# A change to a kernel

A Trainium2 kernel in raw Bass. Each change is traced through the code before it is run; then its result is given, and at the end why.

## The inputs

From the reference program:

~~~python
kernel_name = 'mk_decoder_postln_d1_seqx_r8_a095b8'
~~~

The reference program's inputs, by name, type and shape:

~~~text
x: float32 [4, 512, 128]
ctx_1024: float32 [4, 77, 128]
L0_attn_Wq: float32 [128, 128]
L0_attn_bq: float32 [128]
L0_attn_Wk: float32 [128, 128]
L0_attn_bk: float32 [128]
L0_attn_Wv: float32 [128, 128]
L0_attn_bv: float32 [128]
L0_attn_Wpos: float32 [128, 128]
L0_attn_Wf: float32 [128, 128]
L0_attn_bf: float32 [128]
L0_attn_u: float32 [16, 8]
L0_attn_v: float32 [16, 8]
L0_attn_gamma: float32 [128]
L0_attn_beta: float32 [128]
L0_xattn_wq: float32 [128, 128]
L0_xattn_wk: float32 [128, 128]
L0_xattn_wv: float32 [128, 128]
L0_xattn_wo: float32 [128, 128]
L0_xattn_bo: float32 [128]
L0_ffn_Wg: float32 [128, 8]
L0_ffn_bg: float32 [8]
L0_ffn_W1: float32 [8, 128, 512]
L0_ffn_b1: float32 [8, 512]
L0_ffn_W2: float32 [8, 512, 128]
L0_ffn_b2: float32 [8, 128]
~~~

## The kernel

This version passes the check below. Parts that the changes do not touch are left out, as marked.

~~~python
from contextlib import ExitStack
import numpy as np
import concourse.bass as bass
from concourse import mybir
F32 = mybir.dt.float32
F32R = mybir.dt.float32r
ALU = mybir.AluOpType
ACT = mybir.ActivationFunctionType
AX_X = mybir.AxisListType.X
P = 128
B, S, D = 4, 512, 128
H, HD = 16, 8
NT = B * S // P
QB = S // P
HG = 4
BAND = 32
M2 = 77
E = 8
HID = 4 * D
EPS = 1e-5
PASSES = (0, 0), (0, 1), (1, 0)
SCALE = float(D) ** -0.5
SCALE2 = float(HD) ** -0.5
ITS = B * HG
UNITS = 4 * QB
WST = 2 * P + 4
LAG = 3
ROW = S + 1
RUNS = 32
RUN_ROWS = S // RUNS
RUN_PITCH = 8752
RING = 5
NEGS = 5
HUGE = 3.4028234663852886e38
def first(p):
    return isinstance(p, int) and p == 0
def decoder_kernel(nc, t, out):
    with ExitStack() as ctx:
        def sb(name, shape, dt=F32):
            return ctx.enter_context(nc.sbuf_tensor(name, shape, dt))
        def sem(name):
            return ctx.enter_context(nc.semaphore(name))
        ident = sb("ident", [P, P])
        epsc = sb("epsc", [P, 1])
        attn = sb("attn", [P, NT, D])
        psum = ctx.enter_context(nc.psum_tensor("psum", [P, 8, 512], F32))
        xr = sb("xr", [P, NT, D])
        c = {"ctx": sb("c_ctx", [M2, B, D]), "wf": sb("c_wf", [P, D]), "bf": sb("c_bf", [P, D]),
             "bo": sb("c_bo", [P, D]), "wq2": sb("c_wq2", [P, HG, P]), "wk2": sb("c_wk2", [P, HG, P]),
             "wv2": sb("c_wv2", [P, D]), "wo2": sb("c_wo2", [P, D]), "negc": sb("c_negc", [P, 6])}
        c_loaded = sem("cross_inputs_loaded")
        self_attention(nc, t, ident, epsc, attn, psum, xr, c, c_loaded)
        with ExitStack() as late:
            def lsb(name, shape, dt=F32):
                return late.enter_context(nc.sbuf_tensor(name, shape, dt))
            x2T = lsb("x2T", [P, B * S])
            x2Th = lsb("x2Th", [P, B * S], F32R)
            x2Tl = lsb("x2Tl", [P, B * S], F32R)
            q2s = lsb("q2s", [P, B, HG, S], F32R)
# ... lines 60 to 65 stand in the diff
    return bands.rearrange("p j (w a) c -> p j w a c", a=2)[:, :, :, a, (HD + 1) * a:BAND]
def place(n):
    it, k = n // UNITS, n % UNITS
    return it, k, k // QB, k % QB
def self_attention(nc, t, ident, epsc, attn, psum, xr, c, c_loaded):
    with ExitStack() as ctx:
        def sb(name, shape, dt=F32):
            return ctx.enter_context(nc.sbuf_tensor(name, shape, dt))
        def sem(name):
            return ctx.enter_context(nc.semaphore(name))
        flat = nc.dram_tensor("bd_rows", (3, 4, (RUNS + 1) * RUN_PITCH), F32).ap()
        padded = flat.rearrange("i h (g w) -> i h g w", g=RUNS + 1)
        xnT = sb("xnT", [P, B * S])
        v_all = sb("v_all", [P, NT, D])
        wst = sb("wst", [P, HG, WST])
        bias = sb("bias", [P, HG, 3])
        biasm = sb("biasm", [P, HG, 3])
        lom = sb("lom", [P, 2])
        pos = sb("pos", [P, HG, S], F32R)
        staged = sb("staged", [P, 4, QB, ROW])
        x = xr
        st = sb("ln_st", [P, NT, 6])
        mv = sb("ln_mv", [P, NT, 2])
        rstd = sb("ln_rstd", [P, NT])
        gb = sb("gb", [P, 2])
        wv = sb("wv", [P, P])
        bvb = sb("bvb", [P, P])
        x_in = [sem(f"a_x_loaded{q}") for q in range(B)]
        id_in = sem("a_ident_loaded")
        pos_in = sem("a_positions_loaded")
        v_in = sem("a_values_loaded")
        w_in = sem("a_stack_weights_loaded")
        ss = sem("a_sums")
        stat = sem("a_stats")
        sq = sem("a_sqrt")
        rs = sem("a_rstd")
        xhs = sem("a_xhat_first")
        xhp = sem("a_xhat_others")
        tp = sem("a_transposed")
        xe = sem("a_xnT")
        vp = sem("a_v_psum")
        ve = sem("a_v")
        pp = sem("a_pos_psum")
        ph = sem("a_pos_high")
        pl = sem("a_pos_done")
        bs = sem("a_bias")
        epsm = sem("a_eps")
        warm = sem("a_warm")
        padz = sem("a_pad_zero")
        hi = sb("hi", [P, 2, S], F32R)
        qvs = sb("qvs", [P, 2, S], F32R)
        qus = sb("qus", [P, 3, S], F32R)
        ks = sb("ks", [P, 2, S], F32R)
        ksz = sb("ksz", [P, 2, 4, S], F32R)
        bd = sb("bd", [P, RING, QB, S])
        xh = bd[:, 4, :, :].rearrange("p r (a d) -> p (r a) d", d=D)
        posh = bd[:, 3, :, :].bitcast(F32R)
        wposc = bd[:, 2, 0, :].rearrange("p (g r) -> p g r", g=HG)
        peT = bd[:, 2, 1, :]
        neg = sb("neg", [P, NEGS, S])
        nmax = sb("nmax", [P, NEGS])
        probT = sb("probT", [P, 2, 4, QB, P])
        vz = sb("vz", [P, 2, QB, 4, BAND])
        oT = sb("oT", [P, 2, P])
        rinv = sb("rinv", [P, 2, 8])
        psA = [psum[:, k, :] for k in range(2)]
        psT = [psum[:, 2 + k, :] for k in range(2)]
        psD = psum[:, 4:6, :]
        psG = psum[:, 6, :]
        psO = psum[:, 7, :]
        s_proj = sem("s_projected")
        s_high = sem("s_high")
        s_stk = sem("s_stacked")
# ... lines 139 to 183 left out
        def shifted(h):
            skew = RUN_PITCH - RUN_ROWS
            return flat[h // 4 % 3, h % 4, RUN_PITCH + S:RUN_PITCH + S + RUNS * skew].rearrange("(g w) -> g w", g=RUNS)[
                :, 0:RUN_ROWS * S].rearrange("g (p c) -> g p c", c=QB * S)
        with nc.Block() as block:
# ... lines 189 to 239 left out
            def _(pool):
# ... lines 241 to 251 left out
                def shift(n):
                    pool.wait_ge(s_neg, n + 1)
                    pool.tensor_scalar(neg[:, n % NEGS, :], neg[:, n % NEGS, :],
                                       nmax[:, n % NEGS:n % NEGS + 1], None,
                                       ALU.subtract).then_inc(s_sub, 1)
# ... lines 257 to 277 left out
                for i in range(QB, NT):
                    pool.tensor_scalar(xh[:, i, :], x[:, i, :], mv[:, i, 0:1], rstd[:, i:i + 1],
                                       ALU.subtract, ALU.mult).then_inc(xhp, 1)
# ... lines 281 to 297 left out
            def _(act):
# ... lines 299 to 327 left out
                def rows_T(q):
                    act.wait_ge(tp, q + 1)
                    act.activation(xnT[:, q * S:(q + 1) * S].rearrange("e (p t) -> e t p", t=QB),
# ... lines 331 to 380 left out
            def _(v):
                def stack(m, kind, it, bank=psG):
# ... lines 383 to 385 left out
                    v.scalar_tensor_tensor(stack_of(kind, it), as_stack(kind, bank),
                                           bias[:, it % HG, kind:kind + 1],
                                           as_stack(kind, hi[:, m % 2, :].bitcast(F32)), ALU.add,
                                           ALU.subtract).then_inc(s_stk, 1)
# ... lines 390 to 405 left out
                def shift(n):
                    v.wait_ge(s_neg, n + 1)
                    v.tensor_scalar(neg[:, n % NEGS, :], neg[:, n % NEGS, :], nmax[:, n % NEGS:n % NEGS + 1], None,
                                    ALU.subtract).then_inc(s_sub_even, 1)
# ... lines 410 to 427 left out
                def pos_low(g):
                    v.wait_ge(ph, g + 1)
                    v.tensor_tensor(pos[:, g, :], psA[POS_BANK[g]], posh[:, g, :].bitcast(F32),
                                    ALU.subtract).then_inc(pl, 1)
# ... lines 432 to 448 left out
                for i in range(QB):
                    v.tensor_scalar(xh[:, i, :], x[:, i, :], mv[:, i, 0:1], rstd[:, i:i + 1],
                                    ALU.subtract, ALU.mult).then_inc(xhs, 1)
# ... lines 452 to 504 left out
            def _(pe):
                def project(kind, it, bank=psG, used=None):
# ... lines 507 to 511 left out
                    pe.matmul(bank, wst[:, g, half], xnT[:, S * b:S * b + S], start=True,
# ... lines 513 to 648 left out
def cross_attention(nc, t, ident, epsc, attn, xr, c, x2T, x2Th, x2Tl, x1, q2s, w, psum):
    with ExitStack() as ctx:
        def sb(name, shape, dt=F32):
            return ctx.enter_context(nc.sbuf_tensor(name, shape, dt))
        T = QB
        wide = sb("attT", [P, B, S])
# ... lines 655 to 661 left out
        q2h = sb("q2h", [P, 2, S], F32R)
# ... lines 663 to 684 left out
        with nc.Block() as block:
# ... lines 686 to 691 left out
            def _(pool):
                pool.memset(v2z[:], 0.0).then_inc(s["zeroed"], 1)
                pool.memset(v2o[:, :, :, HD:HD + 1], 1.0).then_inc(s["zeroed"], 1)
                def bring_q(b, k):
                    pool.wait_ge(s["zeroed"], 2)
                    if k >= 2 or not first(b):
                        pool.wait_ge(s["score"], CU * b + 2 * k - 2)
                    pool.tensor_copy(q2w[:, k % 2, :, :], q2s[:, bass.ds(b, 1), :, k * P:(k + 1) * P]
                                     .rearrange("p a g i -> p (a g) i")).then_inc(s["q_tile"], 1)
                def bring_v(b, k):
                    pool.wait_ge(s["zeroed"], 2)
                    if k >= 2 or not first(b):
# ... lines 704 to 737 left out
            def _(act):
# ... lines 739 to 801 left out
                def evac(b, u):
                    if u >= 2 or not first(b):
# ... lines 804 to 809 left out
                def out_T(b, k):
                    act.wait_ge(s["pv"], CU * b + 2 * k + 2)
                    if k >= 2 or not first(b):
# ... lines 813 to 820 left out
                def slot(b, u):
                    if u >= 2 or not first(b):
                        exp(b, u)
                    finish(b, u)
                    if u < CLEAD and not first(b):
# ... lines 826 to 842 left out
                def x2_T(b):
                    act.wait_ge(s["x2T_ps"], b + 1)
                    act.activation(x2T[:, S * b:S * b + S], psum[:, 4 + b, :], ACT.Copy).then_inc(s["x2T"], 1)
                    act.activation(x2Th[:, S * b:S * b + S], psum[:, 4 + b, :], ACT.Copy).then_inc(s["x2T_high"], 1)
                def first_gelu(ch):
                    if ch == 0:
# ... lines 849 to 851 left out
                    act.wait_ge(w.hidden_ps, ch + 1)
                    act.activation(w.hf[:, ch, :], psum[:, ch, :], ACT.Gelu_apprx_tanh,
                                   bias=w.b1[:, 0, ch:ch + 1]).then_inc(w.gelu, 1)
                    act.activation(w.hh[:, 0, ch, :], psum[:, ch, :], ACT.Gelu_apprx_tanh,
                                   bias=w.b1[:, 0, ch:ch + 1]).then_inc(w.gelu_high, 1)
# ... lines 857 to 876 left out
            def _(v):
# ... lines 878 to 891 left out
                def normalise(tiles, dst, sq, inv, done, n=1):
# ... lines 893 to 896 left out
                    for i in tiles:
                        v.tensor_scalar(dst[:, i, :], y[:, i, :], mv[:, i, 0:1], rstd[:, i:i + 1],
                                        ALU.subtract, ALU.mult).then_inc(done, 1)
# ... lines 900 to 904 left out
                def query_stack(n):
                    v.wait_ge(s["q_high"], n + 1)
                    v.scalar_tensor_tensor(q2s[:, n // HG, n % HG, :], psum[:, 4 + n % HG, :], SCALE2,
# ... lines 908 to 911 left out
                def shift(b, u):
# ... lines 913 to 916 left out
                    if u >= 4 or not first(b):
                        v.wait_ge(s["turned"], 2 * (CU * b + u - 3))
                    v.tensor_tensor(pr[:, u % 4, :, :].rearrange("p (g r) m -> p g r m", g=2), scores_of(u),
                                    mx[:, u % 2, :].rearrange("p (g r a) -> p g r a", g=2, a=1)
                                    .to_broadcast([P, 2, 4, M2]), ALU.subtract).then_inc(s["sub"], 1)
# ... lines 922 to 924 left out
                v.scalar_tensor_tensor(k2s[:].rearrange("p g b m -> p g (b m)"), psum[:, 4:8, 0:B * M2], 1.0,
                                       k2h[:].rearrange("p g b m -> p g (b m)").bitcast(F32), ALU.mult,
                                       ALU.add).then_inc(s["k_stack"], 1)
                sums(1)
                query_stacks(0, 1)
                hat(1)
                query_stacks(2, 3)
                sums(2)
                query_stacks(4, 5)
                hat(2)
                query_stacks(6, 7)
                sums(3)
                v.wait_ge(s["v_ps"], 1)
                for b in range(B):
                    v.tensor_copy(v2o[:, b, :, 0:HD], psum[0:M2, 0, b * D:(b + 1) * D]
                                  .rearrange("m (h d) -> m h d", h=H)).then_inc(s["v2"], 1)
                query_stacks(8, 9)
                hat(3)
                query_stacks(10, 11)
                shift(0, 0)
                query_stacks(12)
                shift(0, 1)
                query_stacks(13, 14, 15)
                def norm(b, k):
                    n = psum[:, bankN, 0:2 * P].rearrange("p (w c) -> p w c", c=BAND)[:, :, 0:2 * HD + 2].rearrange(
                        "p w (a c) -> p w a c", a=2)
                    inv = rin[:, k % 2, :].rearrange("p (w a x) -> p w a x", a=2, x=1)
                    v.wait_ge(s["oN_ps"], T * b + k + 1)
                    v.reciprocal(inv, n[:, :, :, HD:HD + 1]).then_inc(s["inv"], 1)
                    v.wait_ge(s["inv"], T * b + k + 1)
                    for g in range(2):
                        last = v.tensor_tensor(at2[:, bass.ds(T * b + k, 1), g * P // 2:(g + 1) * P // 2]
                                               .rearrange("p x (a r d) -> p (x r) a d", a=2, r=4),
                                               n[:, 4 * g:4 * g + 4, :, 0:HD],
                                               inv[:, 4 * g:4 * g + 4, :, :].to_broadcast([P, 4, 2, HD]), ALU.mult)
                        last.then_inc(s["at2"], 1)
                def finish(b, u):
                    if u >= 6 and u % 2 == 0:
                        norm(b, (u - 6) // 2)
                def slot(b, u):
                    finish(b, u)
                    if u < CLEAD and not first(b):
                        finish(b - 1, u + CU)
                    if u >= 2 or not first(b):
                        shift(b, u)
                for u in range(CLEAD):
                    slot(0, u)
                with v.Fori(0, B - 1) as b:
                    for u in range(CLEAD, CU):
                        slot(b, u)
                    for u in range(CLEAD):
                        slot(b + 1, u)
                for u in range(CLEAD, CU):
                    slot(B - 1, u)
                def sums2(b):
                    residual_and_stats((b,), s["y2_ps"], s["res2"], s["st2"], ready=s["x1bo"])
                    means(range(T * b, T * b + T), s["st2"], s["mv2"])
                def hat2(b):
                    normalise(range(T * b, T * b + T), x2, s["sq2"], s["rstd2"], s["x2"], b + 1)
                def low2(b):
                    v.wait_ge(s["x2T_high"], b + 1)
                    v.tensor_tensor(x2Tl[:, S * b:S * b + S], x2T[:, S * b:S * b + S],
                                    x2Th[:, S * b:S * b + S].bitcast(F32), ALU.subtract).then_inc(s["x2T_low"], 1)
                for u in range(CU, CU + 3):
                    finish(B - 1, u)
                sums2(0)
                sums2(1)
                for u in range(CU + 3, CU + CLEAD):
                    finish(B - 1, u)
                hat2(0)
                sums2(2)
                hat2(1)
                sums2(3)
# ... lines 998 to 1006 stand in the diff
                    for k in range(T):
                        last = pe.transpose(psum[:, bank, k * P:(k + 1) * P], src[:, T * b + k, :], ident[:])
                    last.then_inc(done, 1)
                def times(bank, src, w, done):
                    for k in range(T):
                        last = pe.matmul(psum[:, bank, k * P:(k + 1) * P], src[:, k * P:(k + 1) * P], w,
                                         start=True, stop=True)
                    last.then_inc(done, 1)
                def self_out(b):
                    pe.wait_ge(s["attT"], b + 1)
                    times(b, wide[:, b, :], c["wf"][:], s["y_ps"])
                def queries(b):
                    pe.wait_ge(s["x1T"], b + 1)
                    for n in range(HG * b, HG * b + HG):
                        if n >= HG:
                            pe.wait_ge(s["q_stack"], n - HG + 1)
                        pe.matmul(psum[:, 4 + n % HG, :], c["wq2"][:, n % HG, :], x1T[:, b, :], start=True,
                                  stop=True).then_inc(s["q_ps"], 1)
                def turn_x1(b):
                    pe.wait_ge(s["x1"], T * (b + 1))
                    turn(b, x1, b, s["x1T_ps"])
                def scores(b, u):
                    k, h = u // 2, u % 2
                    if u >= 2 or not first(b):
                        pe.wait_ge(s["sub"], CU * b + u - 1)
                    if h == 0:
                        pe.wait_ge(s["q_tile"], T * b + k + 1)
                    for a in range(2):
                        g = 2 * h + a
                        last = pe.matmul(psum[:, 2 * (u % 2) + a, 0:4 * M2], q2w[:, k % 2, g, :],
                                         k2z[:, g, bass.ds(b, 1), :, :].rearrange("p a r m -> p (a r m)"),
                                         start=True, stop=True)
                    last.then_inc(s["score"], 1)
                turn(0, attn, 0, s["attT_ps"])
                turn(1, attn, 1, s["attT_ps"])
                for b in range(B):
                    last = pe.transpose(psum[:, 4, b * M2:(b + 1) * M2], c["ctx"][:, b, :], ident[0:M2, 0:M2])
                last.then_inc(s["cT_ps"], 1)
                self_out(0)
                pe.wait_ge(s["cT"], 1)
                for g in range(HG):
                    last = pe.matmul(psum[:, 4 + g, 0:B * M2], c["wk2"][:, g, :],
                                     cT[:].rearrange("p b m -> p (b m)"), start=True, stop=True)
                last.then_inc(s["k_ps"], 1)
                self_out(1)
                turn(2, attn, 2, s["attT_ps"])
                turn_x1(0)
                pe.wait_ge(s["k_stack"], 1)
                queries(0)
                turn(3, attn, 3, s["attT_ps"])
                self_out(2)
                turn_x1(1)
                queries(1)
                self_out(3)
                turn_x1(2)
                for b in range(B):
                    last = pe.matmul(psum[0:M2, 0, b * D:(b + 1) * D], cT[:, b, :], c["wv2"][:], start=True,
                                     stop=True)
                last.then_inc(s["v_ps"], 1)
                queries(2)
                turn_x1(3)
                pe.wait_ge(s["k_band"], 4)
                pe.wait_ge(s["v2"], B)
                scores(0, 0)
                pe.wait_ge(s["x1T"], B)
                scores(0, 1)
                queries(3)
                def turn_probs(b, u):
                    pe.wait_ge(s["exp"], CU * b + u + 1)
                    if first(b) and u == 0:
                        pe.wait_ge(s["q_stack"], B * HG)
                    for a in range(2):
                        if u or not first(b):
# ... lines 1080 to 1084 left out
                def weigh(b, u):
# ... lines 1086 to 1089 left out
                    if h == 0 and (k or not first(b)):
# ... lines 1091 to 1098 left out
                def turn_out(b, k):
                    pe.wait_ge(s["oT"], T * b + k + 1)
                    if k or not first(b):
# ... lines 1102 to 1112 left out
                def slot(b, u):
                    if u >= 2 or not first(b):
                        scores(b, u)
                    finish(b, u)
                    if u < CLEAD and not first(b):
# ... lines 1118 to 1128 left out
                    pe.wait_ge(s["at2"], 2 * T * (b + 1))
                    turn(b, at2, b, s["at2T_ps"])
                def cross_out(b):
                    pe.wait_ge(s["at2T"], b + 1)
                    times(b, wide[:, b, :], c["wo2"][:], s["y2_ps"])
                def turn_x2(b):
                    pe.wait_ge(s["x2"], T * (b + 1))
                    turn(4 + b, x2, b, s["x2T_ps"])
                def logits(b):
                    if b == 0:
                        pe.wait_ge(s["x2T_high"], 1)
                        pe.wait_ge(w.consts_in, 16 * 4)
                    pe.wait_ge(s["x2T"], b + 1)
                    for i in range(T * b, T * b + T):
                        last = pe.matmul(psum[:, 4, i * E:(i + 1) * E], x2T[:, i * P:(i + 1) * P], w.wg[:],
                                         start=True, stop=True)
                    if b == B - 1:
                        last.then_inc(w.logits, 1)
                def first_hidden(ch):
                    if ch == 0:
                        pe.wait_ge(w.split_done, 1)
                        pe.wait_ge(s["res2"], B)
                        pe.wait_ge(s["x2T_low"], 1)
                    parts = (w.w1h, w.w1l), (x2Th, x2Tl)
                    for a, x in PASSES:
                        last = pe.matmul(psum[:, ch, :], parts[0][a][:, 0, ch * P:(ch + 1) * P], parts[1][x][:, 0:S],
                                         start=(a, x) == PASSES[0], stop=(a, x) == PASSES[-1])
                    last.then_inc(w.hidden_ps, 1)
                finish(B - 1, CU)
                pe.wait_ge(s["sub"], B * CU)
                turn_at2(0)
                finish(B - 1, CU + 1)
                turn_at2(1)
                turn_at2(2)
                cross_out(0)
                finish(B - 1, CU + 2)
                cross_out(1)
                cross_out(2)
                finish(B - 1, CU + 3)
                def keep_busy(columns):
                    pe.matmul(psum[:, bankO, 0:columns], ident[:], c["wq2"][:, 0:columns // P, :], start=True, stop=True)
                finish(B - 1, CU + 4)
                keep_busy(4 * P)
                keep_busy(4 * P)
                turn_at2(3)
                keep_busy(3 * P)
                cross_out(3)
                turn_x2(0)
                keep_busy(4 * P)
                logits(0)
                turn_x2(1)
                keep_busy(4 * P)
                logits(1)
                turn_x2(2)
                first_hidden(0)
                logits(2)
                turn_x2(3)
                first_hidden(1)
                logits(3)
                first_hidden(2)
                first_hidden(3)
class ExpertWeights:
    def __init__(self, sb, sem):
        C = HID // P
        self.w1, self.w2 = sb("w1", [P, 2, HID]), sb("w2", [P, 2, C, D])
        self.w1h, self.w1l = sb("w1h", [P, 2, HID], F32R), sb("w1l", [P, 2, HID], F32R)
        self.w2h, self.w2l = sb("w2h", [P, 2, C, D], F32R), sb("w2l", [P, 2, C, D], F32R)
        self.b1 = sb("b1", [P, 2, C])
        self.b2 = sb("b2", [P, E])
        self.b2e = sb("b2e", [P, 2])
        self.wg, self.bg = sb("wg", [P, E]), sb("bg", [P, E])
        self.order = sb("order", [P, E])
        self.selw = sb("gate_sel", [P, NT, BAND])
# ... lines 1202 to 1207 stand in the diff
                         (self.order[:], t["order"]), (self.b2[:], t["b2"])):
            sp.dma_start(dst, src).then_inc(self.consts_in, 16)
    def load(self, sp, t, e, par):
        sp.dma_start(self.w1[:, par, :], t["w1"][bass.ds(e, 1)].rearrange("a p n -> p (a n)")
                     ).then_inc(self.loaded[par], 16)
        sp.dma_start(self.w2[:, par, :, :], t["w2"][bass.ds(e, 1)].rearrange("a (c p) n -> p (a c) n", p=P)
                     ).then_inc(self.loaded[par], 16)
        sp.dma_start(self.b1[:, par, :], t["b1"][bass.ds(e, 1)].rearrange("a p c -> p (a c)")
                     ).then_inc(self.loaded[par], 16)
    def split(self, pool, e, par, turn, used=None):
        pool.wait_ge(self.loaded[par], 48 * (turn + 1))
        if used is not None:
            pool.wait_ge(used, B * (e - 1))
        pool.wait_ge(self.consts_in, 16 * 4)
        pool.tensor_copy(self.b2e[:, par:par + 1], self.b2[:, bass.ds(e, 1)]).then_inc(self.shifts, 1)
        pool.tensor_copy(self.w1h[:, par, :], self.w1[:, par, :]).then_inc(self.high, 1)
        pool.wait_ge(self.high, 2 * e + 1)
        pool.tensor_tensor(self.w1l[:, par, :], self.w1[:, par, :], self.w1h[:, par, :].bitcast(F32),
                           ALU.subtract).then_inc(self.split_done, 1)
        pool.tensor_copy(self.w2h[:, par, :, :], self.w2[:, par, :, :]).then_inc(self.high, 1)
        pool.wait_ge(self.high, 2 * e + 2)
        pool.tensor_tensor(self.w2l[:, par, :, :], self.w2[:, par, :, :], self.w2h[:, par, :, :].bitcast(F32),
                           ALU.subtract).then_inc(self.split_done, 1)
def experts(nc, t, ident, epsc, x2T, x2Th, x2Tl, w, psum, out):
    with ExitStack() as ctx:
        def sb(name, shape, dt=F32):
            return ctx.enter_context(nc.sbuf_tensor(name, shape, dt))
        def sem(name):
            return ctx.enter_context(nc.semaphore(name))
        C = HID // P
        STEPS = 2 * B
        HEAD = 4
        pr = sb("gate_p", [P, NT, E])
        left = sb("gate_left", [P, NT, E])
        hit = sb("gate_hit", [P, NT, E])
        selw = w.selw
        sel = selw[:, :, 0:E]
        m = sb("gate_m", [P, NT])
        selS = sb("selS", [P, S])
        gate_rows = nc.dram_tensor("gate_rows", (E, B, S), F32).ap()
        accT = x2T[:].rearrange("p (b i) -> p b i", b=B)
# ... lines 1249 to 1261 stand in the diff
        bankY, YS, SEL_BANK = 4, 4, 7
        PAIRS = E // 2
        with nc.Block() as block:
            @block.sync
            def _(sp):
                def bring_share(e, par):
                    sp.dma_start(share[:, par, :], gate_rows[bass.ds(e, 1)].rearrange("e b i -> e (b i)")
                                 .to_broadcast([P, B * S])).then_inc(share_in[par], 16)
                sp.wait_ge(s["selS"], 1)
                for b in range(B):
                    sp.dma_start(gate_rows[:, b, :], selS[BAND * b:BAND * b + E, :]).then_inc(s["gate_rows"], 16)
                sp.wait_ge(s["gate_rows"], 16 * B)
                bring_share(0, 0)
                bring_share(1, 1)
                with sp.Fori(1, PAIRS) as p:
                    for par in range(2):
                        sp.wait_ge(w.loaded[par], 48)
                        sp.wait_ge(w.gelu_high, B * C * (2 * p + par - 1))
                        w.load(sp, t, 2 * p + par, par)
                        sp.wait_ge(s["weighted"], B * (2 * p + par - 1))
                        bring_share(2 * p + par, par)
                for b in (2, 0, 1, 3):
                    if b < 2:
                        sp.wait_ge(s["final_act"], QB * (b + 1))
                    else:
                        sp.wait_ge(s["final"], QB * (b - 1))
                    sp.dma_start(out[b].rearrange("(p t) d -> p t d", t=QB),
                                 fin[:, QB * b:QB * b + QB, :]).then_inc(s["stored"], 16)
                sp.wait_ge(s["stored"], 16 * B)
            @block.gpsimd
            def _(pool):
                with pool.Fori(1, PAIRS) as p:
                    for par in range(2):
                        w.split(pool, 2 * p + par, par, p, used=s["weighted"])
            @block.scalar
            def _(act):
                def hidden(p, k, chunks=range(C)):
                    par = k // B
                    if k % B == 0:
                        act.wait_ge(w.loaded[par], 48 * (p + 1))
                    for c in chunks:
# ... lines 1303 to 1309 stand in the diff
                            act.wait_ge(s["out_ps"], STEPS * p + k - 1)
                        act.activation(hh[:, k % 2, c, :], psum[:, c, :], ACT.Gelu_apprx_tanh,
                                       bias=w.b1[:, par, c:c + 1]).then_inc(w.gelu_high, 1)
                def scaled(i):
                    act.activation(fin[:, i, :], psum[:, i // QB, i % QB * P:(i % QB + 1) * P], ACT.Identity,
                                   bias=shiftc[:, i:i + 1], scale=rstd[:, i:i + 1]).then_inc(s["final_act"], 1)
                hidden(0, 0, range(2, C))
                act.wait_ge(s["gate_step"], 3)
                act.activation(pr[:], pr[:], ACT.Exp).then_inc(s["gate_exp"], 1)
                hidden(0, 1)
                hidden(0, 2)
                act.wait_ge(s["sel_ps"], 1)
                act.activation(selS[:], psum[:, SEL_BANK, :], ACT.Copy).then_inc(s["selS"], 1)
                for k in range(3, HEAD):
                    hidden(0, k)
                with act.Fori(0, PAIRS - 1) as p:
                    for k in range(HEAD, STEPS):
                        hidden(p, k)
                    for k in range(HEAD):
                        hidden(p + 1, k)
                for k in range(HEAD, STEPS):
                    hidden(PAIRS - 1, k)
                for part in (slice(0, NT - QB), slice(NT - QB, NT)):
                    act.wait_ge(s["mv"], part.stop)
                    act.activation(rstd[:, part], mv[:, part, 1], ACT.Sqrt, bias=epsc[:, 0:1]).then_inc(s["sq"], 1)
                    if part.start == 0:
                        act.wait_ge(s["shift"], 1)
                        for i in range(QB):
                            scaled(i)
                for i in range(QB, 2 * QB):
                    scaled(i)
            @block.vector
            def _(v):
                step = [0]
                def link(ins):
                    step[0] += 1
                    ins.then_inc(s["gate_step"], 1)
                    if step[0] in MEANWHILE:
                        low_chunk(0, 1, MEANWHILE.index(step[0]))
                    v.wait_ge(s["gate_step"], step[0])
                def per_tile(a):
                    return a.rearrange("p (t a) -> p t a", a=1).to_broadcast([P, NT, E])
                def all_tiles(a):
                    return a.rearrange("p (a e) -> p a e", a=1).to_broadcast([P, NT, E])
# ... lines 1354 to 1360 stand in the diff
                v.wait_ge(w.consts_in, 16 * 4)
                v.wait_ge(w.logits, 1)
                v.wait_ge(w.zeroed, 1)
                link(v.tensor_tensor(pr[:], psum[:, 4, 0:NT * E].rearrange("p (t e) -> p t e", e=E),
# ... lines 1365 to 1371 stand in the diff
                    v.wait_ge(s["out_ps"], STEPS * p + k + 1)
                    if b == 0:
                        v.wait_ge(share_in[par], 16 * (p + 1))
                        v.wait_ge(w.shifts, 2 * p + par + 1)
                    v.scalar_tensor_tensor(part[:, k % 2, :], psum[:, bankY + k % YS, :],
                                           w.b2e[:, par:par + 1], share[:, par, S * b:S * b + S],
                                           ALU.add, ALU.mult).then_inc(s["weighted"], 1)
                    v.wait_ge(s["weighted"], STEPS * p + k + 1)
                    v.tensor_tensor(accT[:, b, :], accT[:, b, :], part[:, k % 2, :], ALU.add).then_inc(s["acc"], 1)
                def slot(p, k):
                    low(p, k)
                    if k >= 2:
                        add(p, k - 2)
                    elif not first(p):
                        add(p - 1, STEPS + k - 2)
                for k in range(2, HEAD):
                    low(0, k)
                for k in range(2, HEAD):
                    add(0, k - 2)
                with v.Fori(0, PAIRS - 1) as p:
                    for k in range(HEAD, STEPS):
                        slot(p, k)
                    for k in range(HEAD):
                        slot(p + 1, k)
                for k in range(HEAD, STEPS):
                    slot(PAIRS - 1, k)
                add(PAIRS - 1, STEPS - 2)
                def stats(b):
                    v.wait_ge(s["accT_ps"], b + 1)
                    for i in range(QB * b, QB * b + QB):
                        v.bn_stats(st[:, i, :], psum[:, b, i % QB * P:(i % QB + 1) * P]).then_inc(s["st"], 1)
                def means(tiles):
                    v.wait_ge(s["st"], tiles.stop)
                    for i in range(tiles.start, tiles.stop):
                        v.bn_aggr(mv[:, i, :], st[:, i, :]).then_inc(s["mv"], 1)
                def inverse(n, tiles):
                    v.wait_ge(s["sq"], n)
                    v.reciprocal(rstd[:, tiles], rstd[:, tiles]).then_inc(s["rstd"], 1)
                    v.wait_ge(s["rstd"], n)
                def normalise(b):
                    for i in range(QB * b, QB * b + QB):
                        v.tensor_scalar(fin[:, i, :], psum[:, b, i % QB * P:(i % QB + 1) * P],
                                        mv[:, i, 0:1], rstd[:, i:i + 1], ALU.subtract,
                                        ALU.mult).then_inc(s["final"], 1)
                others, last = slice(0, NT - QB), slice(NT - QB, NT)
                on_act = slice(0, 2 * QB)
                for b in range(B - 2):
                    stats(b)
                add(PAIRS - 1, STEPS - 1)
                stats(B - 2)
                means(others)
                stats(B - 1)
                inverse(1, others)
                v.scalar_tensor_tensor(shiftc[:, on_act], mv[:, on_act, 0], -1.0, rstd[:, on_act], ALU.mult,
                                       ALU.mult).then_inc(s["shift"], 1)
                means(last)
                normalise(B - 2)
                inverse(2, last)
                normalise(B - 1)
            @block.tensor
            def _(pe):
                def hidden(p, k, c):
                    par, b = k // B, k % B
                    n = C * (STEPS * p + k) + c
                    if b == 0 and c == 0:
                        pe.wait_ge(w.split_done, 2 * (2 * p + par) + 1)
                    if k or not first(p):
                        pe.wait_ge(w.gelu_high, n + 1 - C)
                    parts = (w.w1h, w.w1l), (x2Th, x2Tl)
                    for a, x in PASSES:
                        last = pe.matmul(psum[:, c, :], parts[0][a][:, par, c * P:(c + 1) * P],
                                         parts[1][x][:, b * S:(b + 1) * S], start=(a, x) == PASSES[0],
                                         stop=(a, x) == PASSES[-1])
                    last.then_inc(w.hidden_ps, 1)
                def down(p, k, c):
                    par, b = k // B, k % B
                    n = C * (STEPS * p + k) + c
                    if c == 0:
                        if b == 0:
                            pe.wait_ge(w.split_done, 2 * (2 * p + par) + 2)
                        if first(p) and bankY + k == SEL_BANK:
# ... lines 1453 to 1459 stand in the diff
                                         parts[1][x][:, k % 2, c, :], start=c == 0 and (a, x) == PASSES[0],
                                         stop=c == C - 1 and (a, x) == PASSES[-1])
                    if c == C - 1:
                        last.then_inc(s["out_ps"], 1)
                def turn_sel():
                    pe.wait_ge(s["gate_step"], GATE_STEPS)
                    for b in range(B):
                        for q in range(QB):
                            last = pe.matmul(psum[BAND * b:BAND * b + BAND, SEL_BANK, q * P:(q + 1) * P],
                                             selw[:, QB * b + q, :], ident[:], start=True, stop=True)
                    last.then_inc(s["sel_ps"], 1)
                def slot(p, k):
                    for c in range(C):
                        hidden(p, k, c)
                        if k:
                            down(p, k - 1, c)
                        elif not first(p):
                            down(p - 1, STEPS - 1, c)
                slot(0, 1)
                for c in range(C):
                    hidden(0, 2, c)
                    if c == C - 1:
                        turn_sel()
                    down(0, 1, c)
                for k in range(3, HEAD):
                    slot(0, k)
                with pe.Fori(0, PAIRS - 1) as p:
                    for k in range(HEAD, STEPS):
                        slot(p, k)
                    for k in range(HEAD):
                        slot(p + 1, k)
                for k in range(HEAD, STEPS):
                    slot(PAIRS - 1, k)
                def turn_sum(b):
                    pe.wait_ge(s["acc"], E * B - B + b + 1)
                    pe.wait_ge(w.gelu_high, C * (E * B - 1) + b + 1)
                    for q in range(QB):
                        last = pe.transpose(psum[:, b, q * P:(q + 1) * P], accT[:, b, q * P:(q + 1) * P], ident[:])
                    last.then_inc(s["accT_ps"], 1)
                for c in range(C):
                    down(PAIRS - 1, STEPS - 1, c)
                    turn_sum(c) if c < B - 1 else None
                turn_sum(B - 1)
GATE_STEPS = 25
MEANWHILE = 14, 18, 21, 24
def choose(v, link, gexp, pr, left, hit, sel, m, order, per_tile, all_tiles):
    v.wait_ge(gexp, 1)
    link(v.tensor_reduce(m[:], pr[:], AX_X, ALU.add))
    link(v.reciprocal(m[:], m[:]))
    link(v.tensor_tensor(pr[:], pr[:], per_tile(m[:]), ALU.mult))
    link(v.tensor_copy(left[:], pr[:]))
    for n in range(2):
        link(v.tensor_reduce(m[:], left[:], AX_X, ALU.max))
        link(v.tensor_tensor(hit[:], left[:], per_tile(m[:]), ALU.is_ge))
        link(v.tensor_tensor(hit[:], hit[:], all_tiles(order[:]), ALU.mult))
        link(v.tensor_reduce(m[:], hit[:], AX_X, ALU.max))
        link(v.tensor_tensor(hit[:], all_tiles(order[:]), per_tile(m[:]), ALU.is_equal))
        link(v.scalar_tensor_tensor(left[:], hit[:], -2.0, left[:], ALU.mult, ALU.add))
    link(v.tensor_scalar(hit[:], left[:], 0.0, None, ALU.is_lt))
    link(v.tensor_tensor(sel[:], pr[:], hit[:], ALU.mult))
    link(v.tensor_reduce(m[:], sel[:], AX_X, ALU.add))
    link(v.tensor_scalar(m[:], m[:], 1e-8, None, ALU.add))
    link(v.reciprocal(m[:], m[:]))
    link(v.tensor_tensor(sel[:], sel[:], per_tile(m[:]), ALU.mult))
def in_bands(a):
    a = np.asarray(a)
    out = np.zeros(a.shape[:-1] + (HG, 4, BAND), a.dtype)
    src = a.reshape(a.shape[:-1] + (HG, 4, HD))
    for k in range(3):
        out[..., k * HD:(k + 1) * HD] = src
    return out.reshape(a.shape[:-1] + (HG, P))
def shape_constants():
    f32 = np.float32
# ... lines 1533 to 1535 left out
    j = np.arange(S)[None, :]
# ... lines 1537 to 1545 left out
def kernel(x, ctx_1024, L0_attn_Wq, L0_attn_bq, L0_attn_Wk, L0_attn_bk, L0_attn_Wv, L0_attn_bv, L0_attn_Wpos,
# ... lines 1547 to 1572 left out
    out = nc.dram_tensor("out_0", (B, S, D), F32, kind="ExternalOutput").ap()
# ... lines 1574 to 1576 left out
~~~

## The check

Each version is built for the chip and then run in the instruction-level simulator with its race detector on. The run must end, and the outputs must be finite and agree with the reference within bounds. A version can fail by a data race, a semaphore race, a deadlock, NaN or inf, wrong values, a read of memory that it has not written, or a refusal by the build. The simulator fills memory that was never written with NaN and refuses most reads of bytes that still belong to an earlier tile.

## Change 1, to the kernel above

~~~diff
--- before.py
+++ after.py
@@ -60,6 +60,7 @@
             w = ExpertWeights(lsb, sem)
             x1 = lsb("x1", [P, NT, D])
             w.hf, w.hh = x1[:].rearrange("p (c t) d -> p c (t d)", c=HID // P), q2s[:, 0:2, :, :]
+            w.hl = q2s[:, 2:4, :, :]
             cross_attention(nc, t, ident, epsc, attn, xr, c, x2T, x2Th, x2Tl, x1, q2s, w, psum)
             experts(nc, t, ident, epsc, x2T, x2Th, x2Tl, w, psum, out)
 def half_band(bands, a):
@@ -998,9 +999,15 @@
                 hat2(2)
                 low2(0)
                 hat2(3)
+                def first_gelu_low(ch):
+                    v.wait_ge(w.gelu_high, ch + 1)
+                    v.tensor_tensor(w.hl[:, 0, ch, :], w.hf[:, ch, :], w.hh[:, 0, ch, :].bitcast(F32),
+                                    ALU.subtract).then_inc(w.gelu_low, 1)
                 low2(1)
                 low2(2)
+                first_gelu_low(0)
                 low2(3)
+                first_gelu_low(1)
             @block.tensor
             def _(pe):
                 def turn(bank, src, b, done):
@@ -1202,6 +1209,7 @@
         self.loaded = [sem("e_w_in0"), sem("e_w_in1")]
         self.consts_in, self.logits, self.hidden_ps = sem("e_consts_in"), sem("e_logits"), sem("e_hidden_ps")
         self.gelu, self.gelu_high, self.zeroed = sem("e_gelu"), sem("e_gelu_high"), sem("e_gate_zeroed")
+        self.gelu_low = sem("e_gelu_low")
         self.high, self.split_done, self.shifts = sem("e_w_high"), sem("e_w_split"), sem("e_b2_column")
     def load_consts(self, sp, t):
         for dst, src in ((self.wg[:], t["wg"]), (self.bg[:], t["bg"].to_broadcast([P, E])),
@@ -1249,13 +1257,13 @@
         part = sb("part", [P, 2, S])
         share = sb("share", [P, 2, B * S])
         hf, hh = w.hf, w.hh
-        hl = sb("hl", [P, 2, C, S], F32R)
+        hl = w.hl
         fin = sb("final", [P, NT, D])
         st = sb("st3", [P, NT, 6])
         mv = sb("mv3", [P, NT, 2])
         rstd = sb("rstd3", [P, NT])
         shiftc = sb("shift3", [P, NT])
-        names = ["gate_step", "gate_exp", "sel_ps", "selS", "gate_rows", "gelu_low", "out_ps", "weighted",
+        names = ["gate_step", "gate_exp", "sel_ps", "selS", "gate_rows", "out_ps", "weighted",
                  "acc", "accT_ps", "st", "mv", "sq", "rstd", "shift", "final", "final_act", "stored"]
         s = {n: ctx.enter_context(nc.semaphore("e_" + n)) for n in names}
         share_in = [sem("e_share_in0"), sem("e_share_in1")]
@@ -1303,7 +1311,7 @@
                         n = C * (STEPS * p + k) + c
                         act.wait_ge(w.hidden_ps, n + 1)
                         if k or not first(p):
-                            act.wait_ge(s["gelu_low"], n + 1 - C)
+                            act.wait_ge(w.gelu_low, n + 1 - C)
                         act.activation(hf[:, c, :], psum[:, c, :], ACT.Gelu_apprx_tanh,
                                        bias=w.b1[:, par, c:c + 1]).then_inc(w.gelu, 1)
                         if c == 0 and (k >= 2 or not first(p)):
@@ -1354,7 +1362,7 @@
                 def low_chunk(p, k, c):
                     v.wait_ge(w.gelu_high, C * (STEPS * p + k) + c + 1)
                     v.tensor_tensor(hl[:, k % 2, c, :], hf[:, c, :], hh[:, k % 2, c, :].bitcast(F32),
-                                    ALU.subtract).then_inc(s["gelu_low"], 1)
+                                    ALU.subtract).then_inc(w.gelu_low, 1)
                 def low(p, k):
                     for c in range(C):
                         low_chunk(p, k, c)
@@ -1365,7 +1373,8 @@
                                      all_tiles(w.bg[:]), ALU.add))
                 link(v.tensor_reduce(m[:], pr[:], AX_X, ALU.max))
                 link(v.tensor_tensor(pr[:], pr[:], per_tile(m[:]), ALU.subtract))
-                low(0, 0)
+                for c in range(2, C):
+                    low_chunk(0, 0, c)
                 choose(v, link, s["gate_exp"], pr, left, hit, sel, m, w.order, per_tile, all_tiles)
                 def add(p, k):
                     b, par = k % B, k // B
@@ -1453,7 +1462,7 @@
                             pe.wait_ge(s["selS"], 1)
                         if k >= YS or not first(p):
                             pe.wait_ge(s["weighted"], STEPS * p + k - YS + 1)
-                    pe.wait_ge(s["gelu_low"], n + 1)
+                    pe.wait_ge(w.gelu_low, n + 1)
                     parts = (w.w2h, w.w2l), (hh, hl)
                     for a, x in PASSES:
                         last = pe.matmul(psum[:, bankY + k % YS, :], parts[0][a][:, par, c, :],
~~~

### Trace

1. The diff, hunk by hunk.
 - Hunk 1 adds `w.hl = q2s[:, 2:4, :, :]`, beside `w.hh` on `q2s[:, 0:2]`.
 - Hunk 2 adds `first_gelu_low(0)` and `(1)` to the vector stream of `cross_attention`, around `low2(3)`.
 - Hunk 3 adds the semaphore `w.gelu_low`, named `e_gelu_low`.
 - Hunk 4 replaces the tensor `hl` with `w.hl` and drops `gelu_low` from `names`.
 - Hunks 5, 6 and 8 rename a wait on scalar, an increment on vector and a wait on tensor.
 - Hunk 7 replaces `low(0, 0)` with chunks 2 and 3.

2. Shape and dtype of the new view. `q2s` is `[P, B, HG, S]` F32R with B = 4, HG = 4, S = 512. `q2s[:, 2:4, :, :]` is `[128, 2, 4, 512]`. The old `hl` was `[P, 2, C, S]` F32R with C = 512 / 128 = 4, so it matches. `w.hh` covers batches 0 and 1 and `w.hl` covers batches 2 and 3, with no shared byte. `q2s` comes from `lsb`, whose stack `late` encloses both calls, so the bytes live through `experts`. SBUF use in `experts` falls by 16384 bytes per partition.

3. Are the operands of the added instruction legal? The output is F32R in SBUF, and the inputs are `w.hf[:, ch, :]` (F32, a view of `x1`) and `w.hh[...].bitcast(F32)`. Each is 128 partitions from partition 0 and 512 elements. Both inputs start in the same quadrant, so the Trainium skill's page on VectorE (two inputs in different quadrants) raises nothing here. The form is the one `low_chunk` uses.

4. Who still reads `q2s` batch 2 when `first_gelu_low(0)` writes `q2s[:, 2, 0, :]`? The printed reader is gpsimd: `pool.tensor_copy(q2w[...], q2s[:, bass.ds(b, 1), ...]).then_inc(s["q_tile"], 1)`. There are 4 tiles per batch, 16 in all. Tensor's `scores(b, u)` waits `q_tile >= T*b + k + 1`; for b = 3, k = 3 that is 16. Those scores come before `first_hidden(0)` in tensor's stream, the latter increments `hidden_ps`, scalar waits for `hidden_ps >= 1` before `gelu_high`, and vector waits `gelu_high >= 1`. The chain pool, tensor, scalar, vector covers all 16 reads. The earlier writers of these bytes are vector's `query_stack` calls, whose count `q_stack >= B * HG` tensor awaits in `turn_probs`, also upstream. The suspicion of an overwrite under a reader is closed by `pe.wait_ge(s["q_tile"], T * b + k + 1)`.

5. Does `hf` hold the data when vector reads it? Scalar writes `w.hf[:, ch, :]` with `w.gelu`, then `w.hh[:, 0, ch, :]` with `w.gelu_high`. Vector waits only on the later one. The skill's TensorE page describes scalar's queue as strict FIFO. Both instructions read 512 columns from the same bank, and the second's completion is awaited. The retained `low_chunk` relies on the same implication for chunks 2 and 3, so the new reads add no different ordering requirement, and the `hh` half is directly covered.

6. Does scalar run chunks 0 and 1 inside the cross block? In `experts` scalar starts with `hidden(0, 0, range(2, C))`, whose first wait is `hidden_ps >= 3`, and its first `gelu_high` must be number 3 to match `low_chunk(0, 0, 2)`. So `first_gelu(0)` and `(1)` are the two earlier increments. The call order in lines 857 to 876 is left out.

7. Can the new vector waits close a cycle? `first_gelu_low(0)` needs `gelu_high` 1, hence `hidden_ps` 1. `first_hidden(0)` waits `split_done >= 1` (pool and DMA), `res2 >= 4` (vector, `sums2(3)`, already issued) and `x2T_low >= 1` (`low2(0)`, already issued). Tensor reaches it after `turn_x2(2)`, needing `x2 >= 12`, from `hat2(2)`. If scalar places `x2_T(3)` before its first gelu, that needs `turn_x2(3)`, which waits `x2 >= 16`, from `hat2(3)`, also earlier in vector's stream. The work behind the new wait is `low2(3)`, and the printed tensor waits on `x2T_low` ask for 1 only. `first_gelu_low(1)` needs `first_hidden(1)`, which adds no new vector condition. Lines 849 to 851 in `first_gelu` are left out; no printed line makes them depend on `low2(3)`.

8. Counts on `gelu_low`. Before: chunks 0..3 gave 1..4 in `experts`. Now the cross block gives 1 and 2, and the loop `for c in range(2, C)` gives 3 and 4. `low_chunk(0, 1, c)` then gives 5..8 at gate steps 14, 18, 21 and 24. Scalar's `hidden(0, 1)` at c = 0 has n = 4 and waits `gelu_low >= 1`; at c = 3, `>= 4`. Tensor's `down(0, 0, 0)` waits `>= 1`, `down(0, 0, 3)` `>= 4`. In the loop, p = 1, k = 4, c = 2: n = 4*12 + 2 = 50; scalar waits 47, and tensor's `down` for that chunk waits 51. Last: n = 127, waits 124 and 128. The total of 128 is unchanged, vector is the only incrementer, and no old name `s["gelu_low"]` remains in the printed uses. The name `e_gelu_low` is created once, since the list entry is gone.

9. Gate phase progress. Step 14 calls `low_chunk(0, 1, 0)`, waiting `gelu_high >= 5`. Scalar supplies it after `gate_step >= 3` and `hidden_ps >= 5`; tensor's `hidden(0, 1, 0)` needs `gelu_high >= 1`. None waits on step 14. Steps total 3 + 4 + 12 + 6 = 25 = `GATE_STEPS`; low chunks are not linked, so dropping two shifts no step.

10. Reuse of `hl` slots in the loop. Slot k % 2 is rewritten for k after scalar's `gelu_high` of the same chunk, and at c = 0 scalar waits `out_ps >= STEPS*p + k - 1`, meaning `down(k - 2)` has finished reading that slot. For k = 2 that is `out_ps >= 1`. `low_chunk` inherits this through `gelu_high`. Slot 1 is `q2s[:, 3]`, first written by `low_chunk(0, 1, 0)`, whose chain also runs behind the 16 `q_tile` tiles. `hf[:, c]` for step 1 is overwritten only after `gelu_low >= c + 1`, which the moved chunks feed.

11. Weighing. The riskiest access is vector's write of `q2s[:, 2, 0, :]` while the cross block is still open; the `q_tile` wait in `scores`, followed by `hidden_ps` and `gelu_high`, closes it. The residual risk sits in the omitted waits of `first_gelu` and any omitted alias of `q2s`. The forecast is a pass.

Verdict before the run: it passes the check (chance of passing: 88 in 100).

### Result

The version failed with a data race.

~~~text
PsumBankConflict: PSUM bank conflict (core 0): PE WRITE(psum) and the earlier DVE READ(psum) both use PSUM bank 4, partitions 0-31, and nothing orders them: the earlier instruction is DVE instruction #1094 and engine PE is only synchronized with DVE instructions through #1093.
Prior Instruction I-9831 : DVE TensorTensor wait:S[e_gate_zeroed]>=1 out=[dt.float32@gate_p_set:[[128, 128], [1, 128]]] in=[dt.float32@psum_set+2048:[[4096, 128], [1, 128]], dt.float32@bg_set:[[8, 128], [0, 16], [1, 8]]] op=AluOpType.add  update:S[e_gate_step]++1
Current Instruction I-10264 :  PE Matmult wait:S[e_gelu_low]>=1 out=[dt.float32@psum_set+2048:[[4096, 128], [1, 512]]] in=[dt.float32r@q2s_set:[[8192, 128], [1, 512]], dt.float32r@w2h_set:[[1024, 128], [1, 128]]] start_tensor_calc=True stop_tensor_calc=False tile_size=(128, 128) tile_position=(0, 0) 
~~~

## Trying a fix

The message sets tensor's write of PSUM bank 4, waiting `e_gelu_low` >= 1, against vector's gate add, DVE #1094, which reads the logits there and increments `e_gate_step`; tensor is synchronized through #1093 only. The write is the first matmul of `down(0, 0, 0)`: `bankY + 0` is 4. Before the change, count 1 of `gelu_low` came from `low(0, 0)`, behind `link` steps 1 to 3, so it also ordered this read. Now `first_gelu_low(0)` supplies it in the cross block, before step 1; the line moving that increment set the fault off. With the banks kept as they are, a repair must order the first `down` after gate step 1. A `gate_step` wait there keeps the early chunks and leaves `hidden(0, 1, 0)` unheld. Bank 5 needs `gelu_low` 5, behind step 14, and bank 7 has `selS`.

~~~diff
--- before.py
+++ after.py
@@ -1459,4 +1459,6 @@
                         if b == 0:
                             pe.wait_ge(w.split_done, 2 * (2 * p + par) + 2)
+                        if first(p) and k == 0:
+                            pe.wait_ge(s["gate_step"], 1)
                         if first(p) and bankY + k == SEL_BANK:
                             pe.wait_ge(s["selS"], 1)
~~~

Vector's gate add increments `gate_step` on completion, so the count of 1 covers exactly DVE #1094, the only printed vector read of the logits. Step 1 needs `logits`, `zeroed` and `consts_in`, none behind `down(0, 0, 0)`, so no cycle forms. Later increments follow the counted one, because `link` waits after each step. The remaining risk is a second fault hidden behind this one, on a reused buffer or in a left-out line; it looks small. Chance of passing: 90 in 100.

The patched version passed the check.

The run confirms that ordering the first `down` behind gate step 1 is enough for the check; the patched version was not run on a chip. The patch cures the fault: the wait is met by completion of the logits read itself. It keeps every hunk of the change. It gives up only the freedom of the first `down`, and of the tensor work queued behind it, to start before that read. No left-out line was guessed at.

## Why change 1 failed

The rule is the Trainium skill's, on its PSUM page: accesses of two engines to one bank and quadrant need a semaphore between them. Before the change `gelu_low >= 1` gave that order by its place in vector's stream; `split_done >= 2` comes from gpsimd and says nothing of vector. A chip would be exposed too: an overlap raises `PSUM_COLLISION` with mostly wrong reads, and an earlier matmul with `start=True` would overwrite logits not yet read.

The trace in hindsight. Step 8 stopped short. It recorded rightly that tensor's `down(0, 0, 0)` waits `>= 1` and that the total is unchanged, but matching counts do not show that the ordering is preserved. It did not ask what else increment number 1 had followed in vector's stream, although hunk 7 shows `low(0, 0)` standing below the gate's `link` calls.

No step visited PSUM bank 4. Step 9 followed `gate_step` only for progress. Step 10 treated `down` as a reader of the `hl` slots and not as a writer of PSUM. Step 11 therefore named the wrong riskiest place: the `q_tile` chain of step 4 concerns the new write to `q2s`, while the ordering that the moved increment used to carry went unexamined.

The counts in steps 8, 9 and 10 recount correctly; the false conclusion is the forecast of a pass in step 11.

Step 6 has a slip without effect on the result: the first wait of `hidden(0, 0, range(2, C))` is `act.wait_ge(w.loaded[par], 48 * (p + 1))`, because `k % B == 0`, and `hidden_ps >= 3` comes after it.

To carry over. When an increment moves earlier in an engine's stream, list every access it used to follow, and for each waiter on that count check whether it relied on one of them, including PSUM banks that are reused for another purpose.
